# Folding the cross-attention gate into the output-projection weights and the normalised residual, and moving the addition of x into the attention steps

A Trainium2 kernel in raw Bass, reviewed for correctness before it was run.

## The reference

~~~python
import numpy as np
import jax
import jax.numpy as jnp
def _softmax(x, axis=-1):
    return jax.nn.softmax(x, axis=axis)
def _gelu(x):
    return jax.nn.gelu(x, approximate=True)
def _silu(x):
    return jax.nn.silu(x)
def _sigmoid(x):
    return jax.nn.sigmoid(x)
def _layernorm(x, axis=-1, eps=1e-05):
    m = jnp.mean(x, axis=axis, keepdims=True)
    v = jnp.var(x, axis=axis, keepdims=True)
    return (x - m) / jnp.sqrt(v + eps)
def _scatter_add(tgt, idx, src, axis=0):
    return tgt.at[idx].add(src)
def _segment_sum(src, seg, n):
    return jax.ops.segment_sum(src, seg, n)
kernel_name = 'mk_flamingo_gated_d1_seqx_r8_d55453'
def setup_inputs(seed: int=0):
    np.random.seed(seed)
    _w = jnp.asarray
    def _rec_inputs():
        import jax
        import jax.numpy as jnp
        _rk = jax.random.key(seed)
        x = 7.22e-05 + 1 * jax.random.normal(jax.random.fold_in(_rk, 1), (8, 128, 512), jnp.float32)
        _lenS = 128 - jax.random.randint(jax.random.fold_in(_rk, 7), (8,), 0, max(1, 128 // 4) + 1, jnp.int32)
        _lenS2 = 128 - jax.random.randint(jax.random.fold_in(_rk, 8), (8,), 0, max(1, 128 // 4) + 1, jnp.int32)
        _ctx_4096P = jax.random.normal(jax.random.fold_in(_rk, 11), (8, 16, 512), jnp.float32)
        _ctx_4096c = jax.random.dirichlet(jax.random.fold_in(_rk, 511), 0.3 * jnp.ones((16,), jnp.float32), (8, 128))
        _ctx_4096t = jnp.einsum('bsk,bkd->bsd', _ctx_4096c, _ctx_4096P)
        _ctx_4096t = _ctx_4096t * jax.lax.rsqrt(jnp.mean(jnp.square(_ctx_4096t)) + 1e-12) * 0.953939
        ctx_4096 = 4.13588e-05 + 0.999923 * (_ctx_4096t + 0.3 * jax.random.normal(jax.random.fold_in(_rk, 611), (8, 128, 512), jnp.float32))
        _validS = jnp.arange(128)[None, :] < _lenS[:, None]
        _validS2 = jnp.arange(128)[None, :] < _lenS2[:, None]
        _causal = jnp.tril(jnp.ones((128, 128), dtype=bool))
        mask_BxSxS2_bk0 = jnp.logical_not(jnp.broadcast_to(_validS2[:, None, :], (8, 128, 128)))
        _g = jax.random.normal(jax.random.fold_in(_rk, 9001), (2, 1), jnp.float32)
        _g = jnp.sign(_g) * jnp.maximum(jnp.abs(_g), 1.0) + (_g == 0) * 1.0
        g_xattn = _g[0]
        g_ffn = _g[1]
        return (x, ctx_4096, mask_BxSxS2_bk0, g_xattn, g_ffn)
    x, ctx_4096, mask_BxSxS2_bk0, g_xattn, g_ffn = _rec_inputs()
    def _L0_xattn_setup():
        import jax, jax.numpy as jnp
        import numpy as np
        B, LQ, LK, D, H, DH = (2, 128, 128, 512, 32, 128)
        EPS = 1e-05
        def _rmsnorm(x, weight):
            var = jnp.mean(jnp.square(x), axis=-1, keepdims=True)
            return x * jax.lax.rsqrt(var + EPS) * weight
        key = jax.random.key(seed)
        ks = jax.random.split(key, 8)
        scale = 0.02
        return {'hidden_states': jax.random.normal(ks[0], (B, LQ, D), jnp.float32), 'key_value_states': jax.random.normal(ks[1], (B, LK, D), jnp.float32), 'attention_mask': jax.random.randint(ks[2], (B, LQ, LK), 0, 2) > 0, 'position_bias': jax.random.normal(ks[3], (H, LQ, LK), jnp.float32), 'ln_weight': jnp.ones((D,), jnp.float32), 'w_q': jax.random.normal(ks[4], (H * DH, D), jnp.float32) * scale, 'w_k': jax.random.normal(ks[5], (H * DH, D), jnp.float32) * scale, 'w_v': jax.random.normal(ks[6], (H * DH, D), jnp.float32) * scale, 'w_out': jax.random.normal(ks[7], (D, H * DH), jnp.float32) * scale}
    _L0_xattn_all = _L0_xattn_setup()
    _L0_xattn_in = {k: v for k, v in _L0_xattn_all.items() if k in ('position_bias', 'ln_weight', 'w_q', 'w_k', 'w_v', 'w_out')}
    del _L0_xattn_all
    def _L0_ffn_setup():
        import jax, jax.numpy as jnp
        import numpy as np
        SCALING = 32.0 / 16.0
        key = jax.random.key(seed)
        ks = jax.random.split(key, 7)
        B, T, D, O, R, E = (4, 256, 512, 512, 16, 8)
        x = jax.random.normal(ks[0], (B, T, D), dtype=jnp.float32)
        base_W = jax.random.normal(ks[1], (O, D), dtype=jnp.float32) * D ** (-0.5)
        base_b = jax.random.normal(ks[2], (O,), dtype=jnp.float32) * 0.01
        router_W = jax.random.normal(ks[3], (2 * E - 1, D), dtype=jnp.float32) * D ** (-0.5)
        router_b = jax.random.normal(ks[4], (2 * E - 1,), dtype=jnp.float32) * 0.01
        A = jax.random.normal(ks[5], (E, R, D), dtype=jnp.float32) * D ** (-0.5)
        Bm = jax.random.normal(ks[6], (E, O, R), dtype=jnp.float32) * R ** (-0.5)
        assigned_idx = 0
        others = [i for i in range(E) if i != assigned_idx]
        expert_map = jnp.array([assigned_idx] * E + others, dtype=jnp.int32)
        return {'x': x, 'base_W': base_W, 'base_b': base_b, 'router_W': router_W, 'router_b': router_b, 'A': A, 'B': Bm, 'expert_map': expert_map}
    _L0_ffn_all = _L0_ffn_setup()
    _L0_ffn_in = {k: v for k, v in _L0_ffn_all.items() if k in ('base_W', 'base_b', 'router_W', 'router_b', 'A', 'B', 'expert_map')}
    del _L0_ffn_all
    return {'x': x, 'ctx_4096': ctx_4096, 'mask_BxSxS2_bk0': mask_BxSxS2_bk0, 'g_xattn': g_xattn, 'g_ffn': g_ffn, 'L0_xattn_position_bias': _L0_xattn_in['position_bias'], 'L0_xattn_ln_weight': _L0_xattn_in['ln_weight'], 'L0_xattn_w_q': _L0_xattn_in['w_q'], 'L0_xattn_w_k': _L0_xattn_in['w_k'], 'L0_xattn_w_v': _L0_xattn_in['w_v'], 'L0_xattn_w_out': _L0_xattn_in['w_out'], 'L0_ffn_base_W': _L0_ffn_in['base_W'], 'L0_ffn_base_b': _L0_ffn_in['base_b'], 'L0_ffn_router_W': _L0_ffn_in['router_W'], 'L0_ffn_router_b': _L0_ffn_in['router_b'], 'L0_ffn_A': _L0_ffn_in['A'], 'L0_ffn_B': _L0_ffn_in['B'], 'L0_ffn_expert_map': _L0_ffn_in['expert_map']}
def reference(x, ctx_4096, mask_BxSxS2_bk0, g_xattn, g_ffn, L0_xattn_position_bias, L0_xattn_ln_weight, L0_xattn_w_q, L0_xattn_w_k, L0_xattn_w_v, L0_xattn_w_out, L0_ffn_base_W, L0_ffn_base_b, L0_ffn_router_W, L0_ffn_router_b, L0_ffn_A, L0_ffn_B, L0_ffn_expert_map):
    import jax
    import jax.numpy as jnp
    def _L0_xattn_ref(hidden_states, key_value_states, attention_mask, position_bias, ln_weight, w_q, w_k, w_v, w_out):
        import jax, jax.numpy as jnp
        import numpy as np
        B, LQ, LK, D, H, DH = (2, 128, 128, 512, 32, 128)
        EPS = 1e-05
        def _rmsnorm(x, weight):
            var = jnp.mean(jnp.square(x), axis=-1, keepdims=True)
            return x * jax.lax.rsqrt(var + EPS) * weight
        x = _rmsnorm(hidden_states, ln_weight)
        b, lq, _ = x.shape
        lk = key_value_states.shape[1]
        h_q = (x @ w_q.T).reshape(b, lq, H, DH)
        h_k = (key_value_states @ w_k.T).reshape(b, lk, H, DH)
        h_v = (key_value_states @ w_v.T).reshape(b, lk, H, DH)
        score = jnp.einsum('bqhd,bkhd->bhqk', h_q, h_k)
        score = score + position_bias[None]
        m = attention_mask[:, None]
        score = jnp.where(m, score, -jnp.inf)
        score = jax.nn.softmax(score, axis=-1)
        score = jnp.where(m, score, 0.0)
        attn = jnp.einsum('bhqk,bkhd->bqhd', score, h_v).reshape(b, lq, H * DH)
        out = attn @ w_out.T
        return hidden_states + out
    def _L0_ffn_ref(x, base_W, base_b, router_W, router_b, A, B, expert_map):
        import jax, jax.numpy as jnp
        import numpy as np
        SCALING = 32.0 / 16.0
        E = A.shape[0]
        base_out = jnp.einsum('btd,od->bto', x, base_W) + base_b
        logits = jnp.einsum('btd,nd->btn', x, router_W) + router_b
        probs = jax.nn.softmax(logits, axis=-1)
        topk_p, topk_i = jax.lax.top_k(probs, E)
        mapped = expert_map[topk_i]
        onehot = (mapped[..., None] == jnp.arange(E)).astype(x.dtype)
        w = jnp.einsum('btk,btke->bte', topk_p, onehot)
        h = jnp.einsum('btd,erd->bter', x, A)
        lora = jnp.einsum('bter,eor->bto', h * w[..., None], B) * SCALING
        return base_out + lora
    x = x + jnp.tanh(g_xattn[0]) * _L0_xattn_ref(_layernorm(x, axis=-1), ctx_4096, mask_BxSxS2_bk0, L0_xattn_position_bias, L0_xattn_ln_weight, L0_xattn_w_q, L0_xattn_w_k, L0_xattn_w_v, L0_xattn_w_out)
    x = x + jnp.tanh(g_ffn[0]) * _L0_ffn_ref(_layernorm(x, axis=-1), L0_ffn_base_W, L0_ffn_base_b, L0_ffn_router_W, L0_ffn_router_b, L0_ffn_A, L0_ffn_B, L0_ffn_expert_map)
    return x
_drawn_inputs = setup_inputs
def setup_inputs(seed=0):
    import zlib
    import numpy as np
    out = dict(_drawn_inputs(seed))
    spreads = {'L0_xattn_ln_weight': (1.0, 0.2)}
    factors = {'L0_ffn_base_b': 8.0, 'L0_ffn_router_b': 8.0}
    for name, (base, spread) in spreads.items():
        noise = np.random.default_rng([zlib.crc32(name.encode()), seed]).standard_normal(out[name].shape)
        drawn = base * np.exp(spread * noise) if base else spread * noise
        out[name] = jnp.asarray(drawn.astype(out[name].dtype))
    for name, factor in factors.items():
        out[name] = (out[name] * factor).astype(out[name].dtype)
    return out
~~~

## The kernel before

This version passed the check below.

Parts that the change does not touch are left out, as marked.

~~~python
from contextlib import ExitStack
import concourse.bass as bass
from concourse import mybir
F32 = mybir.dt.float32
F32R = mybir.dt.float32r
U8 = mybir.dt.uint8
I32 = mybir.dt.int32
ALU = mybir.AluOpType
ACT = mybir.ActivationFunctionType
AX = mybir.AxisListType
P = 128
B, S, D = 8, 128, 512
H, DH = 32, 128
DC = D // P
HALVES = 2
BH = B // HALVES
TH = BH * S
G = H // 2
UNITS = 4 * G
JOBS = 2 * G
NR, E, R = 15, 8, 16
ER = E * R
RW = ER + 16
LN_EPS = 1e-5
RMS_EPS = 1e-5
LORA_SCALE = 2.0
MASKED = 2.0 ** 100
B11, B21, B12, B22 = 0, 1, 2, 3
X_KEPT = {B11: 0, B21: 1, B22: 2}
T1, T2, T3, T4 = 0, 1, 2, 3
A11, A12, S1, S2, S3, S4, A22, A21 = range(8)
def build(nc, x, ctxT, mask, g_xattn, g_ffn, bias, lnw, wqk, wv, wo, baseT, base_b, loraR, router_b,
          lora_B, expert_map, qk_units, out):
    with ExitStack() as ctx:
        def psum(name, shape):
            return ctx.enter_context(nc.psum_tensor(name, shape, F32))
        def sem(name):
            return ctx.enter_context(nc.semaphore(name))
        def sb(name, shape, dt=F32):
            return ctx.enter_context(nc.sbuf_tensor(name, shape, dt))
# ... lines 41 to 70 left out
        with ExitStack() as first_phase:
            def sb_a(name, shape, dt=F32):
                return first_phase.enter_context(nc.sbuf_tensor(name, shape, dt))
# ... lines 74 to 100 left out
        base_raw = sb("base_raw", [P, DC, D])
        x_again = sb("x_again", [P, BH, D])
        w_loraB_hi, w_loraB_lo = sb("w_loraB_hi", [P, D], F32R), sb("w_loraB_lo", [P, D], F32R)
        v_hi, v_lo = [v_hi0, v_hi1], [v_lo0, v_lo1]
# ... lines 105 to 109 left out
        QP = psum("QP", [P, TH])
# ... lines 111 to 118 left out
        ld_base, ld_lora, ld_loraB = sem("ld_base"), sem("ld_lora"), sem("ld_loraB")
        ld_x2 = [sem("ld_x2A"), sem("ld_x2B")]
        st = [sem(f"st{i}") for i in range(4)]
        stored = [sem("stored0"), sem("stored1")]
        ident_zero, ident_done, consts_done = sem("ident_zero"), sem("ident_done"), sem("consts_done")
        c_hi_done = [sem(f"c_hi_done{k}") for k in range(4)]
        c_lo_done = [sem(f"c_lo_done{k}") for k in range(4)]
        ct_done, xt_done = sem("ct_done"), sem("xt_done")
        t_hi_done = [sem(f"t_hi_done{k}") for k in range(4)]
        t_lo_done = [sem(f"t_lo_done{k}") for k in range(4)]
        s_add, w1_hi, w1_lo, w2_hi, w2_lo = (sem(n) for n in ("s_add", "w1_hi", "w1_lo", "w2_hi", "w2_lo"))
        m_done = {i: sem(f"m{i}_done") for i in range(1, 8)}
        u1_done, u2_done, u3_done = sem("u1_done"), sem("u2_done"), sem("u3_done")
        c11_done, c12_done, c22_done = sem("c11_done"), sem("c12_done"), sem("c22_done")
        unit_hi_done = [sem(f"unit_hi_done{i}") for i in range(4)]
        unit_lo_done = [sem(f"unit_lo_done{i}") for i in range(4)]
        bn_done, stats_done, ms_done = sem("bn_done"), sem("stats_done"), sem("ms_done")
        rstd_done, rms_done = sem("rstd_done"), sem("rms_done")
        hidden_done, xn_done, xt_psum, xev_done = (sem(n) for n in ("hidden_done", "xn_done", "xt_psum", "xev_done"))
        xb_hi_done, xb_lo_done = sem("xb_hi_done"), sem("xb_lo_done")
        tanh_done, mask_done, valid_done = sem("tanh_done"), sem("mask_done"), sem("valid_done")
        wv_hi_done, wv_lo_done = sem("wv_hi_done"), sem("wv_lo_done")
        wo_hi_done, wo_lo_done = sem("wo_hi_done"), sem("wo_lo_done")
        scores_done, pt_done, pv_done = sem("scores_done"), sem("pt_done"), sem("pv_done")
        p_hi_done, a_hi_done, p_lo_done, a_lo_done = (sem(n) for n in (
            "p_hi_done", "a_hi_done", "p_lo_done", "a_lo_done"))
        small_s_done, small_a_done, exp_done = sem("small_s_done"), sem("small_a_done"), sem("exp_done")
        bm_done, bms_done, a_rest_done = sem("bm_done"), sem("bms_done"), sem("a_rest_done")
        s_done, max_done, rinv_done, rscale_done, norm_done = (sem(n) for n in (
            "s_done", "max_done", "rinv_done", "rscale_done", "norm_done"))
        v_done, v_hi_done, v_lo_done = sem("v_done"), sem("v_hi_done"), sem("v_lo_done")
        o_done, acc_done = sem("o_done"), sem("acc_done")
        f_w_hi, f_w_lo = sem("f_w_hi"), sem("f_w_lo")
        f_u, f_x1, f_bn, f_mv = sem("f_u"), sem("f_x1"), sem("f_bn"), sem("f_mv")
        f_stat, f_rstd, f_y = sem("f_stat"), sem("f_rstd"), sem("f_y")
        f_yt, f_yhi, f_ylo = sem("f_yt"), sem("f_yhi"), sem("f_ylo")
        f_rl, f_lg, f_chain, f_exp = sem("f_rl"), sem("f_lg"), sem("f_chain"), sem("f_exp")
        f_hw, f_hwt, f_hwhi, f_hwlo = sem("f_hw"), sem("f_hwt"), sem("f_hwhi"), sem("f_hwlo")
        f_base, f_x1b, f_out, f_tb = sem("f_base"), sem("f_x1b"), sem("f_out"), sem("f_tb")
        block = ctx.enter_context(nc.Block())
        def reached(eng, s, n):
            if not isinstance(n, int) or n > 0:
                eng.wait_ge(s, n)
        def f32(ap):
# ... lines 163 to 168 left out
        X = [flat(Sb)[:, 0:D], flat(Sb)[:, D:2 * D]]
        Y = flat(Ab)[:, 0:D]
        Z = [flat(Ab)[:, D:2 * D], Kb[:, :]]
        xT_bank = [flat(Vb), QP[:, :]]
        ct_raw = [acc[:, 2 * k:2 * k + 2, :] for k in range(4)]
        xt_at = {T1: B11, T3: B12, T2: B22, T4: B21}
        def w_loaded(n):
# ... lines 176 to 190 left out
        RL = [flat(Vb)[:, 0:2 * RW].rearrange("p (i n) -> p i n", i=2),
# ... lines 192 to 194 left out
        FIRST_LATE = 2 * UNITS - B
# ... lines 196 to 199 left out
        LORA_V = 0
        @block.sync
        def _(sp):
# ... lines 203 to 212 left out
            def load_wo(g):
                reached(sp, wo_lo_done, g)
                sp.dma_start(o_raw[:, :, :], wo[g, :, :, :]).then_inc(ld_o, 16)
            def load_bias(g, p):
                reached(sp, bm_done, 4 * g + p - 1)
# ... lines 218 to 230 left out
            for n in range(JOBS + 1):
                if n + 2 < JOBS:
                    load_w(n + 2)
                if n == 1:
                    for k in range(4):
                        sp.wait_ge(t_lo_done[k], 1)
                    for h in range(HALVES):
                        sp.dma_start(acc[:, BH * h:BH * h + BH, :], x[:, BH * h:BH * h + BH, :]).then_inc(ld_x[h], 16)
                if n == 13:
                    sp.wait_ge(xn_done, B)
                    sp.dma_start(row_bc[:, :], base_b.broadcast_to([P, D])).then_inc(ld_bb, 16)
                if n == 19:
# ... lines 243 to 266 left out
            def group(g):
                first, last = (isinstance(g, int) and g == n for n in (0, G - 1))
                for s in range(4):
                    if first and s == 2:
                        for i in range(4):
                            sp.wait_ge(st[i], 16 * JOBS)
                    if not (last and s >= 2):
                        load_unit(4 * g + s + 2, s % 2)
                    if s == 2 and not (isinstance(g, int) and g >= G - 2):
                        load_wv(g + 2)
                    if s == 2 and isinstance(g, int) and g == G - 2:
                        sp.wait_ge(wv_lo_done, G)
                        sp.dma_start(v_raw[:, :, 0:RW], loraR).then_inc(ld_lora, 16)
                    if s == 2 and not last:
                        load_bias(g + 1, 0)
                    if s == 3 and not last:
                        load_wo(g + 1)
                        load_bias(g + 1, 1)
                    if s == 3 and last:
                        sp.wait_ge(wo_lo_done, G)
                        sp.dma_start(o_raw[:, 0, :], lora_B).then_inc(ld_loraB, 16)
                    if first and s == 3:
                        sp.dma_start(base_raw[:, :, :], baseT).then_inc(ld_base, 16)
                        sp.dma_start(x_again[:, :, :], x[:, 0:BH, :]).then_inc(ld_x2[0], 16)
            for g in range(2):
                group(g)
            with sp.Fori(2, G - 2) as g:
                group(g)
            for g in range(G - 2, G):
                group(g)
            sp.wait_ge(f_u, BH)
            sp.dma_start(x_again[:, :, :], x[:, BH:B, :]).then_inc(ld_x2[1], 16)
            for j in range(B):
                sp.wait_ge(f_out, j + 1)
                sp.dma_start(out[:, j, :], out_ring[j % 2]).then_inc(stored[j % 2], 16)
            for done in stored:
                sp.wait_ge(done, 16 * (B // 2))
        @block.gpsimd
        def _(pool):
            pool.memset(ident[:, :], 0.0).then_inc(ident_zero, 1)
            pool.memset(half_neg[:, :], -0.5).then_inc(consts_done, 1)
            pool.iota(eidx[:, :], pattern=[[1, E]], base=0, channel_multiplier=0).then_inc(consts_done, 1)
            pool.wait_ge(ident_zero, 1)
            pool.affine_select(out=ident[:, :], in_=ident[:, :], compare_op=ALU.not_equal, fill=1.0,
                               base=0, pattern=[[-1, P]], channel_multiplier=1).then_inc(ident_done, 1)
            pool.wait_ge(consts_done, 2)
            def context_lo(k):
                pool.wait_ge(c_hi_done[k], 1)
                pool.tensor_tensor(c_lo[:, k, :, :], stage[:, k, :, :], f32(c_hi[:, k, :, :]),
                                   ALU.subtract).then_inc(c_lo_done[k], 1)
# ... lines 317 to 338 left out
            def split_wo_lo(g, q):
                pool.wait_ge(wo_hi_done, g + 1)
                pool.tensor_tensor(o_lo[:, q, :, :], o_raw[:, :, :], f32(o_hi[:, q, :, :]),
                                   ALU.subtract).then_inc(wo_lo_done, 1)
            def bias_and_mask(g, s):
# ... lines 344 to 351 left out
                pool.tensor_tensor(bm[:, :, :], maskneg[:, half * BH:(half + 1) * BH, :],
                                   one.broadcast_to([P, BH, S]), ALU.add).then_inc(bm_done, 1)
            def a_remainder(u, half, p):
                reached(pool, a_lo_done, u)
# ... lines 356 to 359 left out
            def late_low(n, dst, src, hi):
                pool.wait_ge(f_w_hi, n + 1)
                pool.tensor_tensor(dst, src, f32(hi), ALU.subtract).then_inc(f_w_lo, 1)
            def step(g, s, q):
                t = 4 * g + s
                first, last = (isinstance(g, int) and g == n for n in (0, G - 1))
                reached(pool, s_done, t)
                pool.wait_ge(small_s_done, t + 1)
                pool.wait_ge(bm_done, t + 1)
                pool.tensor_tensor(bms[:, :, :], bm[:, :, :], small_s[:, :, :], ALU.add).then_inc(bms_done, 1)
                if not (first and t < 2):
                    a_remainder(t - 2, ((s - 2) % 4) // 2, s % 2)
# ... lines 372 to 422 left out
            for j in range(B):
                if j == 2:
                    late_root(2)
                    late_root(3)
                pool.wait_ge(f_x1, j + 1)
                reached(pool, f_out, j - 1)
                if j < 2:
                    pool.wait_ge(exp_done, UNITS)
                    pool.wait_ge(bms_done, UNITS)
                pool.tensor_tensor(x1b[j % 2], acc[:, j, :], row_bc[:, :], ALU.add).then_inc(f_x1b, 1)
        @block.scalar
        def _(act):
# ... lines 435 to 475 left out
            def c21_hi(n):
                act.wait_ge(m_done[4], n + 1)
                unit_hi(R21, n, X[n % 2])
            def x_evict(j):
                act.wait_ge(xt_psum, j + 1)
                if j == 0:
                    for k in range(4):
                        act.wait_ge(c_lo_done[k], 1)
                act.activation(c_columns(stage, j), xT_bank[j % 2].rearrange("p (c n) -> p c n", c=DC),
                               ACT.Copy).then_inc(xev_done, 1)
            def x_block_hi(k):
                act.wait_ge(t_lo_done[T4], 1)
                act.wait_ge(xev_done, BH * (k // 2 + 1))
                high(x_hi[:, X_KEPT[k], :, :], stage[:, k, :, :], xb_hi_done)
            def x_sum_hi(k, m):
                act.wait_ge(xt_done, {T1: 1, T3: 2, T2: 3, T4: 4}[k])
                act.wait_ge(m_done[m], G)
                high(t_hi[:, k, :, :], stage[:, xt_at[k], :, :], t_hi_done[k])
            def split_wv_hi(g, q):
                act.wait_ge(ld_wv, 16 * (g + 1))
                reached(act, v_done, 4 * g - 4)
                high(v_hi[q][:, :, :], v_raw[:, :, :], wv_hi_done)
            def split_wo_hi(g, q):
                act.wait_ge(ld_o, 16 * (g + 1))
                reached(act, o_done, 8 * g - 8)
                high(o_hi[:, q, :, :], o_raw[:, :, :], wo_hi_done)
            def small_scores(u):
                act.wait_ge(scores_done, u + 1)
                reached(act, bms_done, u)
                if isinstance(u, int) and u == 0:
                    act.wait_ge(c12_done, JOBS)
                act.activation(small_s[:, :, :], Sb[:, :, 1, :], ACT.Copy).then_inc(small_s_done, 1)
            def attention_hi(u, half, p):
                act.wait_ge(pv_done, u + 1)
                high(by_batch(A_hi[:, half, p, :]), Ab[:, :, 0, :], a_hi_done)
            def small_attention(u):
                reached(act, a_rest_done, u)
                act.activation(by_batch(small_a[:, :]), Ab[:, :, 1, :], ACT.Copy).then_inc(small_a_done, 1)
            def exponentials(u):
                act.wait_ge(max_done, u + 1)
                reached(act, norm_done, u)
                for i in range(BH):
                    last = act.activation(p_exp[:, i, :], s_sb[:, i, :], ACT.Exp, bias=negmax[:, i:i + 1],
# ... lines 519 to 529 left out
            def late_high(dst, src):
                high(dst, src, f_w_hi)
            def step(g, s, q):
                t = 4 * g + s
                first, last = (isinstance(g, int) and g == n for n in (0, G - 1))
                if not (first and t < 2):
                    attention_hi(t - 2, ((s - 2) % 4) // 2, s % 2)
                small_scores(t)
                if not (first and t < 2):
                    small_attention(t - 2)
                if not (first and t < 1):
                    probs_hi(t - 1)
                exponentials(t)
# ... lines 543 to 570 left out
            for n in range(1, JOBS + 1):
# ... lines 572 to 591 left out
                if n + 1 < JOBS:
                    last_weights_hi(n + 1)
                c12_hi(n - 1)
                if n == 3:
                    act.wait_ge(ld_gate, 32)
                    act.activation(tgate[:, :], gate[:, :], ACT.Tanh).then_inc(tanh_done, 1)
                if 5 <= n < 5 + B:
                    x_evict(n - 5)
                if n == 9:
                    x_block_hi(B11)
                if n == 10:
                    x_block_hi(B21)
                if n == 13:
                    x_block_hi(B22)
                if n == G - 1:
                    x_sum_hi(T2, 6)
                if n == 23:
                    split_wv_hi(0, 0)
            for g in range(2):
                for s in range(4):
                    step(g, s, g)
            with act.Fori(2, G - 2, 2) as g:
                for q in range(2):
                    for s in range(4):
                        step(g + q, s, q)
            for s in range(4):
                step(G - 2, s, 0)
            for s in range(4):
                step(G - 1, s, 1)
            def y_hi(j):
                act.wait_ge(f_yt, j + 1)
                if j == 0:
                    act.wait_ge(v_done, UNITS)
                high(c_columns(c_hi, j), yT_bank[j % 2].rearrange("p (c n) -> p c n", c=DC), f_yhi)
            def route_exp(h):
                act.wait_ge(f_lg, h + 1)
                act.activation(le[:, :, :], lg[:, :, :], ACT.Exp).then_inc(f_exp, 1)
            def hw_hi(h):
                act.wait_ge(f_hwt, h + 1)
                reached(act, f_base, BH * h)
                high(hwT_hi, Kb[:, :], f_hwhi)
            attention_hi(UNITS - 2, 1, 0)
            small_attention(UNITS - 2)
            y_hi(0)
            y_hi(1)
            y_hi(2)
            y_hi(3)
            act.wait_ge(ld_loraB, 16)
            late_high(w_loraB_hi[:, :], o_raw[:, 0, :])
            probs_hi(UNITS - 1)
            route_exp(0)
            attention_hi(UNITS - 1, 1, 1)
            small_attention(UNITS - 1)
            hw_hi(0)
            for j in range(BH, B):
# ... lines 647 to 650 left out
        def _(dve):
# ... lines 652 to 667 left out
            def weight_sums(n):
                w = w_raw[:, n % 2, :, :]
                dve.wait_ge(ld_w[n % 2], 16 * (n // 2 + 1))
                dve.tensor_tensor(w[:, S1, :], w[:, A21, :], w[:, A22, :], ALU.add).then_inc(s_add, 1)
                dve.tensor_tensor(w[:, S3, :], w[:, A11, :], w[:, A21, :], ALU.subtract).then_inc(s_add, 1)
                dve.wait_ge(s_add, 4 * n + 1)
# ... lines 674 to 679 left out
            def c11(n):
                dve.wait_ge(m_done[2], n + 1)
                dve.wait_ge(u1_done, n + 1)
                reached(dve, unit_lo_done[R11], n)
                dve.tensor_tensor(C11[:, :], Y, U1[:, :], ALU.add).then_inc(c11_done, 1)
            def c22(n):
                dve.wait_ge(m_done[5], n + 1)
                dve.wait_ge(u3_done, n + 1)
                reached(dve, unit_lo_done[R22], n)
                dve.tensor_tensor(C22[:, :], Z[n % 2], U3[:, :], ALU.add).then_inc(c22_done, 1)
            def c12(n):
                dve.wait_ge(m_done[3], n + 1)
                dve.wait_ge(u2_done, n + 1)
                reached(dve, unit_lo_done[R12], n)
                dve.tensor_tensor(C12[:, :], Z[n % 2], U2[:, n % 2, :], ALU.add).then_inc(c12_done, 1)
            def unit_lo(i, n, src):
                dve.wait_ge(unit_hi_done[i], n + 1)
                low(unit_half(i, n, 1), by_batch(src), unit_half(i, n, 0), unit_lo_done[i])
            def layernorm_stats(h):
                dve.wait_ge(ld_x[h], 16)
                for i in range(BH):
                    dve.bn_stats(bn6[:, h, i, :], acc[:, BH * h + i, :]).then_inc(bn_done, 1)
                for i in range(BH):
                    dve.wait_ge(bn_done, 2 * BH * h + i + 1)
                    dve.bn_aggr(mv[:, h, i, :], bn6[:, h, i, :]).then_inc(bn_done, 1)
                dve.wait_ge(bn_done, 2 * BH * (h + 1))
                dve.tensor_scalar(rstd_in[:, h, :], mv[:, h, :, 1], LN_EPS, None, ALU.add).then_inc(stats_done, 1)
            def rms_stats(h):
                dve.wait_ge(rstd_done, h + 1)
                dve.tensor_tensor(rms_in[:, h, :], mv[:, h, :, 1], rstd[:, h, :], ALU.mult).then_inc(ms_done, 1)
                dve.wait_ge(ms_done, h + 1)
                dve.tensor_tensor(rms_in[:, h, :], rms_in[:, h, :], rstd[:, h, :], ALU.mult).then_inc(stats_done, 1)
                dve.wait_ge(stats_done, 3 * h + 2)
                dve.tensor_scalar(rms_in[:, h, :], rms_in[:, h, :], RMS_EPS, None, ALU.add).then_inc(stats_done, 1)
            def normed(j):
                h, i = j // BH, j % BH
# ... lines 716 to 719 left out
                dve.tensor_scalar(acc[:, j, :], acc[:, j, :], mv[:, h, i, 0:1], rstd[:, h, i:i + 1],
                                  ALU.subtract, ALU.mult).then_inc(hidden_done, 1)
                dve.wait_ge(hidden_done, j + 1)
                reached(dve, xt_psum, j - 3)
                dve.scalar_tensor_tensor(out=xn_at[j % BH], in0=acc[:, j, :], scalar=rms_r[:, h, i:i + 1],
                                         in1=row_bc[:, :], op0=ALU.mult, op1=ALU.mult).then_inc(xn_done, 1)
            def x_block_lo(k):
                dve.wait_ge(xb_hi_done, X_KEPT[k] + 1)
# ... lines 728 to 740 left out
            def mask_negative():
                dve.tensor_scalar(maskneg[:, :, :], mask8[:, :, :], 1.0, MASKED, ALU.subtract,
                                  ALU.mult).then_inc(mask_done, 1)
            chained = [0]
            def tick(ins):
# ... lines 746 to 748 left out
            def gated_base_b():
                dve.wait_ge(ld_bb, 16)
                dve.wait_ge(tanh_done, 1)
                dve.tensor_scalar(row_bc[:, :], row_bc[:, :], tgate[:, 1:2], None, ALU.mult).then_inc(f_tb, 1)
            def router_constants():
                dve.wait_ge(ld_small, 32)
# ... lines 755 to 757 left out
                for e in range(E):
                    ins = dve.tensor_scalar(onehot[:, e, :], emap_f[:, :], eidx_f[:, e:e + 1], LORA_SCALE,
                                            ALU.is_equal, ALU.mult)
                tick(ins)
            def scores(u):
                reached(dve, exp_done, u)
                dve.wait_ge(bms_done, u + 1)
                dve.tensor_tensor(s_sb[:, :, :], Sb[:, :, 0, :], bms[:, :, :], ALU.add).then_inc(s_done, 1)
                dve.wait_ge(s_done, u + 1)
                dve.tensor_reduce(negmax[:, :], s_sb[:, :, :], AX.X, ALU.max, negate=True).then_inc(max_done, 1)
            def attention_lo(u, half, p):
                dve.wait_ge(a_rest_done, u + 1)
                dve.tensor_tensor(by_batch(A_lo[:, half, p, :]), Ab[:, :, 0, :], by_batch(a_rest[:, :]),
                                  ALU.add).then_inc(a_lo_done, 1)
            def normalise(u, half):
                dve.wait_ge(exp_done, u + 1)
                dve.reciprocal(rinv[:, :], rowsum[:, :]).then_inc(rinv_done, 1)
                dve.wait_ge(rinv_done, u + 1)
                dve.tensor_tensor(rscale[:, :], rinv[:, :], valid[:, half * BH:(half + 1) * BH],
                                  ALU.mult).then_inc(rscale_done, 1)
                dve.wait_ge(rscale_done, u + 1)
                reached(dve, pt_done, u)
                scale = rscale[:, :].rearrange("p (b o) -> p b o", o=1).broadcast_to([P, BH, S])
                dve.tensor_tensor(p_norm[:, :, :], p_exp[:, :, :], scale, ALU.mult).then_inc(norm_done, 1)
            def probs_lo(u):
                dve.wait_ge(p_hi_done, u + 1)
                low(P_hl[:, :, 1, :], by_batch(QP[:, :]), P_hl[:, :, 0, :], p_lo_done)
            def v_piece_lo(v, i):
                dve.wait_ge(v_hi_done, v + 1)
                low(V_lo[:, 2 * i:2 * i + 2, :], Vb[:, :, :], V_hi[:, 2 * i:2 * i + 2, :], v_lo_done)
            def add_out(n, j, bank):
                dve.wait_ge(o_done, n + 1)
                dve.tensor_tensor(acc[:, j, :], bank[:, :], acc[:, j, :], ALU.add).then_inc(acc_done, 1)
            def step(g, s, q):
                t = 4 * g + s
                first, last = (isinstance(g, int) and g == n for n in (0, G - 1))
                if not first:
                    add_out(2 * t - 8, (2 * s) % B, Ob)
                scores(t)
                if not (first and t < 2):
                    attention_lo(t - 2, ((s - 2) % 4) // 2, s % 2)
                if not (first and t < 1):
                    probs_lo(t - 1)
                if not first:
                    add_out(2 * t - 7, (2 * s + 1) % B, Kb)
                if not (last and s == 3):
                    v_piece_lo(t + 1, (s + 1) % 4)
                normalise(t, s // 2)
            weight_sums(0)
            context_lo(B11)
            first_weights_lo(0)
            context_lo(B21)
            context_sum(T1, B12, B11, 0)
            context_sum(T2, B22, None, 1)
            weight_sums(1)
# ... lines 813 to 849 left out
                    x_block_lo(B11)
                if n == 11:
                    x_block_lo(B21)
                if n == 14:
                    x_block_lo(B22)
                    x_sum(T1, B12, B11, 0)
                    x_sum(T3, B22, B12, 1)
                if n == 15:
                    x_sum(T2, B22, B11, 2)
                    x_sum(T4, B21, B22, 3)
                if n == 18:
                    gated_base_b()
                    router_constants()
                c12(n - 1)
                unit_lo(R12, n - 1, C12[:, :])
                if n == G:
                    x_sum_lo(T3)
                    x_sum_lo(T4)
            for g in range(2):
                for s in range(4):
                    step(g, s, g)
            with dve.Fori(2, G - 2, 2) as g:
                for q in range(2):
                    for s in range(4):
                        step(g + q, s, q)
            for s in range(4):
                step(G - 2, s, 0)
            def x_plus_gated(j):
                dve.wait_ge(acc_done, 2 * UNITS - 2 * B + j + 1)
                if j % BH == 0:
                    dve.wait_ge(ld_x2[j // BH], 16)
                    dve.wait_ge(tanh_done, 1)
                dve.scalar_tensor_tensor(out=acc[:, j, :], in0=acc[:, j, :], scalar=tgate[:, 0:1],
                                         in1=x_again[:, j % BH, :], op0=ALU.mult, op1=ALU.add).then_inc(f_u, 1)
            for s in range(4):
                step(G - 1, s, 1)
                if s == 1:
                    for j in range(BH):
                        x_plus_gated(j)
            def x1(j):
                dve.wait_ge(o_done, FIRST_LATE + j + 1)
                dve.wait_ge(f_u, j + 1)
                dve.scalar_tensor_tensor(out=acc[:, j, :], in0=late_banks[j], scalar=tgate[:, 0:1],
                                         in1=acc[:, j, :], op0=ALU.mult, op1=ALU.add).then_inc(f_x1, 1)
            def x1_spread(j):
                dve.wait_ge(f_x1, j + 1)
                dve.bn_stats(bn6[:, j // BH, j % BH, :], acc[:, j, :]).then_inc(f_bn, 1)
            def x1_stats(j):
                dve.wait_ge(f_bn, j + 1)
                dve.bn_aggr(mv[:, j // BH, j % BH, :], bn6[:, j // BH, j % BH, :]).then_inc(f_mv, 1)
            def x1_tile(j):
                x1(j)
                x1_spread(j)
            def x1_pair_stats(r):
                x1_stats(2 * r)
                x1_stats(2 * r + 1)
                dve.wait_ge(f_mv, 2 * r + 2)
                h, pair = r // 2, slice(2 * (r % 2), 2 * (r % 2) + 2)
                dve.tensor_scalar(rstd_in[:, h, pair], mv[:, h, pair, 1], LN_EPS, None, ALU.add).then_inc(f_stat, 1)
            def y(j):
                h, i = j // BH, j % BH
                if i % 2 == 0:
                    dve.wait_ge(f_rstd, j // 2 + 1)
                reached(dve, f_yt, j - 1)
                dve.tensor_scalar(y_ring[:, j % 2, :], acc[:, j, :], mv[:, h, i, 0:1], rstd[:, h, i:i + 1],
                                  ALU.subtract, ALU.mult).then_inc(f_y, 1)
            def y_lo(j):
                dve.wait_ge(f_yhi, j + 1)
                low(c_columns(c_lo, j), yT_bank[j % 2].rearrange("p (c n) -> p c n", c=DC),
                    c_columns(c_hi, j), f_ylo)
            def logits(h):
                for k in range(2):
                    dve.wait_ge(f_rl, 2 * h + k + 1)
                    bc = rb_bc[:, :].rearrange("p (a n) -> p a n", a=1).broadcast_to([P, 2, NR])
                    tick(dve.tensor_tensor(lg[:, 2 * k:2 * k + 2, :], RL[k][:, :, ER:ER + NR], bc, ALU.add))
                tick(dve.tensor_reduce(lmax[:, :], lg[:, :, :], AX.X, ALU.max))
                top = lmax[:, :].rearrange("p (b o) -> p b o", o=1).broadcast_to([P, BH, NR])
                dve.tensor_tensor(lg[:, :, :], lg[:, :, :], top, ALU.subtract).then_inc(f_lg, 1)
            def route(h):
                dve.wait_ge(f_exp, h + 1)
                tick(dve.tensor_reduce(lsum[:, :], le[:, :, :], AX.X, ALU.add))
                tick(dve.reciprocal(lrec[:, :], lsum[:, :]))
                inv = lrec[:, :].rearrange("p (b o) -> p b o", o=1).broadcast_to([P, BH, NR])
                tick(dve.tensor_tensor(probs[:, :, :], le[:, :, :], inv, ALU.mult))
                for i in range(BH):
                    ins = dve.max(top8[:, i, :], probs[:, i, :])
# ... lines 936 to 941 left out
                one = onehot[:, :, :].rearrange("p (a e) n -> p a e n", a=1).broadcast_to([P, BH, E, NR])
                tick(dve.tensor_tensor(picked, sel, one, ALU.mult))
                tick(dve.tensor_reduce(we[:, :, :], picked, AX.X, ALU.add))
                reached(dve, f_hwt, h)
                dve.wait_ge(pt_done, UNITS)
                for i in range(BH):
                    w = we[:, i, :].rearrange("p (e o) -> p e o", o=1).broadcast_to([P, E, R])
                    ins = dve.tensor_tensor(hw[:, i, :].rearrange("p (e r) -> p e r", e=E),
                                            RL[i // 2][:, i % 2, 0:ER].rearrange("p (e r) -> p e r", e=E), w, ALU.mult)
                ins.then_inc(f_hw, 1)
            def hw_lo(h):
                dve.wait_ge(f_hwhi, h + 1)
                low(hwT_lo, Kb[:, :], hwT_hi, f_hwlo)
            def result(j):
                dve.wait_ge(f_base, j + 1)
                dve.wait_ge(f_x1b, j + 1)
                reached(dve, stored[j % 2], 16 * (j // 2))
                dve.scalar_tensor_tensor(out=out_ring[j % 2], in0=base_bank[j % BH], scalar=tgate[:, 1:2],
                                         in1=x1b[j % 2], op0=ALU.mult, op1=ALU.add).then_inc(f_out, 1)
            x1_tile(0)
            x1_tile(1)
            x1_pair_stats(0)
            attention_lo(UNITS - 2, 1, 0)
            x1_tile(2)
            y(0)
            y(1)
            x1_tile(3)
            x1_pair_stats(1)
            y_lo(0)
            y_lo(1)
            y(2)
            y(3)
            y_lo(2)
            y_lo(3)
            for j in range(BH, B):
                x_plus_gated(j)
            probs_lo(UNITS - 1)
            logits(0)
            route(0)
            attention_lo(UNITS - 1, 1, 1)
            hw_lo(0)
            x1_tile(4)
            x1_tile(5)
            x1_pair_stats(2)
            x1_tile(6)
            y(4)
            y(5)
            x1_tile(7)
            x1_pair_stats(3)
            y_lo(4)
            y(6)
            y_lo(5)
            y(7)
            result(0)
# ... lines 996 to 1006 left out
        def _(pe):
# ... lines 1008 to 1011 left out
            def blocks(bank, n, a, m_hi, m_lo, fresh, done):
                for c in range(2):
                    cols = slice(c * DH, (c + 1) * DH)
                    hi, lo, first = w_hi[:, n % 2, a, cols], w_lo[:, n % 2, a, cols], fresh and c == 0
                    pe.matmul(bank, lo, m_hi[:, c, :], start=first, stop=False, skip_group_check=not fresh)
                    pe.matmul(bank, hi, m_lo[:, c, :], start=False, stop=False, skip_group_check=not fresh)
                    last = pe.matmul(bank, hi, m_hi[:, c, :], start=False, stop=c == 1, skip_group_check=not fresh)
# ... lines 1019 to 1062 left out
            def x_transpose(j):
                if j == 0:
                    pe.wait_ge(ident_done, 1)
                pe.wait_ge(xn_done, j + 1)
                reached(pe, xev_done, j - 1)
                for c in range(DC):
# ... lines 1069 to 1133 left out
            def y_transpose(j):
                pe.wait_ge(f_y, j + 1)
                reached(pe, f_ylo, j - 1)
                if j == 0:
                    pe.wait_ge(p_lo_done, UNITS - 1)
                if j == 1:
                    pe.wait_ge(acc_done, FIRST_LATE)
                if j == BH:
                    pe.wait_ge(f_x1, B)
                for c in range(DC):
                    last = pe.transpose(yT_bank[j % 2][:, c * P:(c + 1) * P], y_ring[:, j % 2, c * P:(c + 1) * P],
                                        ident[:, :])
                last.then_inc(f_yt, 1)
            def step(g, s, q):
                t = 4 * g + s
                first, last = (isinstance(g, int) and g == n for n in (0, G - 1))
                scores(t, g, s)
                if last and s == 3:
                    out_tile(FIRST_LATE - 1, g - 1, 7, 1 - q, Kb[:, :])
                    transpose_probs(t - 1)
                    late_out(0)
                    pe.wait_ge(v_lo_done, UNITS)
                    late_out(1)
                    apply_probs(t - 1, 1, 0, 4 * g + 4)
# ... lines 1158 to 1204 left out
            def lora_and_router(h, k):
                pe.wait_ge(f_w_lo, 3)
                reached(pe, f_hw, h)
                if h == 0:
                    pe.wait_ge(f_x1, BH)
                for i in (2 * k, 2 * k + 1):
                    j = BH * h + i
# ... lines 1212 to 1217 left out
            def base(j):
                i = j % BH
                pe.wait_ge(f_w_lo, 2)
                if j == 0:
                    pe.wait_ge(s_done, UNITS)
                    pe.wait_ge(small_s_done, UNITS)
                if j == 2:
                    pe.wait_ge(a_lo_done, UNITS)
                reached(pe, f_out, j - BH + 1)
                for c in range(DC):
# ... lines 1228 to 1250 left out
            hw_transpose(0)
            pe.wait_ge(p_lo_done, UNITS)
            late_out(4)
            pe.wait_ge(f_hwlo, 1)
# ... lines 1255 to 1277 left out
_INPUTS = ["x", "ctxT", "mask", "g_xattn", "g_ffn", "bias", "lnw", "wqk", "wv", "wo", "baseT", "base_b",
           "loraR", "router_b", "lora_B", "expert_map"]
def kernel(x, ctx_4096, mask_BxSxS2_bk0, g_xattn, g_ffn, L0_xattn_position_bias, L0_xattn_ln_weight,
# ... lines 1281 to 1315 left out
    args = [nc.dram_tensor(n, given[n].shape, mybir.dt.from_np(given[n].dtype), kind="ExternalInput").ap()
            for n in _INPUTS]
    args.append(nc.dram_tensor("qk_units", (UNITS, P, 2, 2 * TH), F32, kind="Internal").ap())
    args.append(nc.dram_tensor("out", (P, B, D), F32, kind="ExternalOutput").ap())
# ... lines 1320 to 1323 left out
~~~

## The change

The kernel used to multiply the accumulated attention output by tanh(g_xattn) and add x at its end, inside the last group for tiles 0 to 3 and after it for tiles 4 to 7. This version has ScalarE scale each loaded `wo` block and each normalised `acc` tile by `tgate[:, 0:1]` beforehand. `acc` then accumulates values that are already gated, and x becomes a plain add. The adds are spread over the steps of group 1 (tiles 0 to 3) and group G-2 (tiles 4 to 7), which shortens the Vector work between the last attention unit and the second layernorm.

~~~diff
--- before.py
+++ after.py
@@ -137,8 +137,9 @@
         hidden_done, xn_done, xt_psum, xev_done = (sem(n) for n in ("hidden_done", "xn_done", "xt_psum", "xev_done"))
         xb_hi_done, xb_lo_done = sem("xb_hi_done"), sem("xb_lo_done")
         tanh_done, mask_done, valid_done = sem("tanh_done"), sem("mask_done"), sem("valid_done")
         wv_hi_done, wv_lo_done = sem("wv_hi_done"), sem("wv_lo_done")
+        wo_gated, gated_done = sem("wo_gated"), sem("gated_done")
         wo_hi_done, wo_lo_done = sem("wo_hi_done"), sem("wo_lo_done")
         scores_done, pt_done, pv_done = sem("scores_done"), sem("pt_done"), sem("pv_done")
         p_hi_done, a_hi_done, p_lo_done, a_lo_done = (sem(n) for n in (
             "p_hi_done", "a_hi_done", "p_lo_done", "a_lo_done"))
@@ -284,8 +285,11 @@
                         load_bias(g + 1, 1)
                     if s == 3 and last:
                         sp.wait_ge(wo_lo_done, G)
                         sp.dma_start(o_raw[:, 0, :], lora_B).then_inc(ld_loraB, 16)
+                    if isinstance(g, int) and g == G - 2 and s == 0:
+                        sp.wait_ge(f_u, BH)
+                        sp.dma_start(x_again[:, :, :], x[:, BH:B, :]).then_inc(ld_x2[1], 16)
                     if first and s == 3:
                         sp.dma_start(base_raw[:, :, :], baseT).then_inc(ld_base, 16)
                         sp.dma_start(x_again[:, :, :], x[:, 0:BH, :]).then_inc(ld_x2[0], 16)
             for g in range(2):
@@ -293,10 +297,8 @@
             with sp.Fori(2, G - 2) as g:
                 group(g)
             for g in range(G - 2, G):
                 group(g)
-            sp.wait_ge(f_u, BH)
-            sp.dma_start(x_again[:, :, :], x[:, BH:B, :]).then_inc(ld_x2[1], 16)
             for j in range(B):
                 sp.wait_ge(f_out, j + 1)
                 sp.dma_start(out[:, j, :], out_ring[j % 2]).then_inc(stored[j % 2], 16)
             for done in stored:
@@ -490,14 +492,23 @@
             def x_sum_hi(k, m):
                 act.wait_ge(xt_done, {T1: 1, T3: 2, T2: 3, T4: 4}[k])
                 act.wait_ge(m_done[m], G)
                 high(t_hi[:, k, :, :], stage[:, xt_at[k], :, :], t_hi_done[k])
+            def gated(j):
+                act.wait_ge(xn_done, j + 1)
+                act.wait_ge(tanh_done, 1)
+                act.activation(acc[:, j, :], acc[:, j, :], ACT.Identity,
+                               scale=tgate[:, 0:1]).then_inc(gated_done, 1)
             def split_wv_hi(g, q):
                 act.wait_ge(ld_wv, 16 * (g + 1))
                 reached(act, v_done, 4 * g - 4)
                 high(v_hi[q][:, :, :], v_raw[:, :, :], wv_hi_done)
             def split_wo_hi(g, q):
                 act.wait_ge(ld_o, 16 * (g + 1))
+                act.wait_ge(tanh_done, 1)
+                act.activation(o_raw[:, :, :], o_raw[:, :, :], ACT.Identity,
+                               scale=tgate[:, 0:1]).then_inc(wo_gated, 1)
+                act.wait_ge(wo_gated, g + 1)
                 reached(act, o_done, 8 * g - 8)
                 high(o_hi[:, q, :, :], o_raw[:, :, :], wo_hi_done)
             def small_scores(u):
                 act.wait_ge(scores_done, u + 1)
@@ -606,8 +617,10 @@
                 if n == G - 1:
                     x_sum_hi(T2, 6)
                 if n == 23:
                     split_wv_hi(0, 0)
+                if G < n <= G + B:
+                    gated(n - G - 1)
             for g in range(2):
                 for s in range(4):
                     step(g, s, g)
             with act.Fori(2, G - 2, 2) as g:
@@ -790,8 +803,10 @@
                 dve.tensor_tensor(acc[:, j, :], bank[:, :], acc[:, j, :], ALU.add).then_inc(acc_done, 1)
             def step(g, s, q):
                 t = 4 * g + s
                 first, last = (isinstance(g, int) and g == n for n in (0, G - 1))
+                if first and s == 3:
+                    dve.wait_ge(gated_done, B)
                 if not first:
                     add_out(2 * t - 8, (2 * s) % B, Ob)
                 scores(t)
                 if not (first and t < 2):
@@ -864,34 +879,33 @@
                 unit_lo(R12, n - 1, C12[:, :])
                 if n == G:
                     x_sum_lo(T3)
                     x_sum_lo(T4)
-            for g in range(2):
-                for s in range(4):
-                    step(g, s, g)
+            def plus_x(j, added):
+                dve.wait_ge(ld_x2[j // BH], 16)
+                dve.wait_ge(acc_done, added)
+                dve.tensor_tensor(acc[:, j, :], acc[:, j, :], x_again[:, j % BH, :], ALU.add).then_inc(f_u, 1)
+            for s in range(4):
+                step(0, s, 0)
+            for s in range(4):
+                step(1, s, 1)
+                plus_x(s, s + 1)
+            dve.wait_ge(f_u, BH)
             with dve.Fori(2, G - 2, 2) as g:
                 for q in range(2):
                     for s in range(4):
                         step(g + q, s, q)
             for s in range(4):
+                dve.wait_ge(f_u, BH + s)
                 step(G - 2, s, 0)
-            def x_plus_gated(j):
-                dve.wait_ge(acc_done, 2 * UNITS - 2 * B + j + 1)
-                if j % BH == 0:
-                    dve.wait_ge(ld_x2[j // BH], 16)
-                    dve.wait_ge(tanh_done, 1)
-                dve.scalar_tensor_tensor(out=acc[:, j, :], in0=acc[:, j, :], scalar=tgate[:, 0:1],
-                                         in1=x_again[:, j % BH, :], op0=ALU.mult, op1=ALU.add).then_inc(f_u, 1)
+                plus_x(BH + s, (2 * G - 4) * BH + (B if s == 3 else BH + s + 1))
+            dve.wait_ge(f_u, B)
             for s in range(4):
                 step(G - 1, s, 1)
-                if s == 1:
-                    for j in range(BH):
-                        x_plus_gated(j)
             def x1(j):
                 dve.wait_ge(o_done, FIRST_LATE + j + 1)
-                dve.wait_ge(f_u, j + 1)
-                dve.scalar_tensor_tensor(out=acc[:, j, :], in0=late_banks[j], scalar=tgate[:, 0:1],
-                                         in1=acc[:, j, :], op0=ALU.mult, op1=ALU.add).then_inc(f_x1, 1)
+                dve.wait_ge(acc_done, FIRST_LATE - B + j + 1)
+                dve.tensor_tensor(acc[:, j, :], late_banks[j], acc[:, j, :], ALU.add).then_inc(f_x1, 1)
             def x1_spread(j):
                 dve.wait_ge(f_x1, j + 1)
                 dve.bn_stats(bn6[:, j // BH, j % BH, :], acc[:, j, :]).then_inc(f_bn, 1)
             def x1_stats(j):
@@ -972,10 +986,8 @@
             y(2)
             y(3)
             y_lo(2)
             y_lo(3)
-            for j in range(BH, B):
-                x_plus_gated(j)
             probs_lo(UNITS - 1)
             logits(0)
             route(0)
             attention_lo(UNITS - 1, 1, 1)
~~~

## The check

The check is the build for the chip, then a run in the instruction-level simulator with its race detector on. The run must end, and the outputs must be finite and agree with the reference within bounds. The ways it can end:

A. it passes
B. a data race: two accesses to the same memory (SBUF, PSUM or DRAM) that nothing orders, a PSUM bank conflict among them
C. a semaphore race: a wait that different increments can meet, or an increment or clear that is not ordered with a wait and can change what the wait sees
D. deadlock or hang: instructions wait on each other for ever, whether the build finds the cycle, the simulator stops, or the run times out
E. NaN or inf turns up in an output or on the way
F. wrong values: finite, but they differ from the reference by more than the check allows
G. a read of memory that was never written or still holds another tile's data, or an access out of bounds
H. the build refuses the kernel: no space, an operand or instruction that the hardware rules do not allow, or a check of the builder such as low-precision accumulation
I. the chip stops the program with an error

## The review, before the run

The constants are G = 16, B = 8, BH = 4, UNITS = 64 and FIRST_LATE = 120.

**Waits on `acc_done` (least trusted).** In the code shown, only `add_out` increments `acc_done`. Each `step(g, s)` with g ≥ 1 makes two calls, `add_out(2 * t - 8, ...)` and `add_out(2 * t - 7, ...)`. After tile n the count is therefore n + 1.

Two places fit the reading that nothing else adds to it. PE's `pe.wait_ge(acc_done, FIRST_LATE)` must mean exactly 120 adds. The old `x_plus_gated` waited for 113 to 116 right after step (15, 1), where the count is 116.

- Group 1: after step (1, s) the count is 2s + 2. `plus_x(s, s + 1)` waits for 1 to 4, and tile j = s has already been added. This is safe.
- Group 14: 13 groups have finished, so the count enters at 104. Step (14, 0) has t = 56 and adds n = 104 and 105, which leaves 106.
- Next comes `plus_x(BH + s, (2 * G - 4) * BH + (B if s == 3 else BH + s + 1))` with s = 0. The value is 28 · 4 + 5 = 117.

Counts 107 to 120 can only come from later `add_out` calls on the same Vector queue, behind this wait. `dve.wait_ge(acc_done, added)` therefore never passes.

PE, ScalarE and GpSimd then starve on `s_done`, `max_done` and `acc_done`. SP stalls on buffers that are never released.

Tiles 4, 5 and 6 were last added in group 13, so counts 101, 102 and 103 would have sufficed. Tile 7 needs 112. Both arms of the conditional give 8 at s = 3, so the special case changes nothing. Even a base of 104 would ask for 109 with only 106 present. No hidden call is likely to rescue it, because the exact waits that passed before fit just these adds.

**`gated_done`.** `gated(j)` runs at n = 17 to 24, giving 8 increments. Vector waits for B in step (0, 3), before the first `add_out`. `gated` waits on `xn_done`, so both the hidden write and the last ungated read are finished. Safe.

**`o_raw`.** The load waits on `wo_lo_done`, and ScalarE waits on `ld_o`. The in-place scale is followed by `act.wait_ge(wo_gated, g + 1)`, and GpSimd reads after `wo_hi_done`. There is one increment per group. The later `lora_B` load goes straight to `late_high`, so it is not gated. Safe.

**`tanh_done`.** It is set once at n == 3 on ScalarE, well before `gated`. The calls to `split_wo_hi` are not shown, but they belong with the attention steps.

**`x_again`.** The first load is issued in group 0 at s == 3, and `plus_x` waits on `ld_x2[0]`. The second load waits `f_u` ≥ 4, which is reached in group 1, so moving it into group 14 overwrites nothing in use. Safe.

**Same-engine order on `acc`.** `plus_x` in group 1 is followed by `dve.wait_ge(f_u, BH)` before group 2 rewrites tiles 0 to 3. In group 14, `f_u` ≥ BH + s precedes each step, and `f_u` ≥ B precedes group 15. `x1` waits for 113 + j, which matches n = 112 + j. These are ordered.

**Operands.** `ACT.Identity` with a [P, 1] fp32 `scale` is legal; the ScalarE page of the Trainium skill (ScalarE: Activation LUTs) allows per-partition pointer scale. The in-place shapes match. Two more semaphores stay under the 256 on the core, of which some are reserved.

**Numerics.** tanh(g)·(hidden + attn·Woᵀ) + x is the same algebra, and the gate is applied before the hi/lo split. Values would agree if the run ended.

The failure needs no particular data or timing. Vector stops in group 14 after step 0, on `acc_done` 106 against 117. No earlier race was found.

Chances: A 2, B 2, C 1, D 92, E 0, F 1, G 1, H 1, I 0.

Forecast: D.

## The result

The version deadlocked.

~~~text
DeadlockException: Deadlock detected!
simulate(): machine quiescent with 6 timeline(s) still parked — deadlock:
  core 0 I-1029: parked on SemWait { wait: SyncWait { sync_type: semaphore, id: 210, ant_name: Some("s_done"), wait_mode: sem_ge_imm, wait_value: Some(58), wait_reg: None }, receive_overhead_ns: 8 }
  core 0 I-2526: parked on SemWait { wait: SyncWait { sync_type: semaphore, id: 211, ant_name: Some("max_done"), wait_mode: sem_ge_imm, wait_value: Some(58), wait_reg: None }, receive_overhead_ns: 4 }
  core 0 I-4100: parked on SemWait { wait: SyncWait { sync_type: semaphore, id: 219, ant_name: Some("acc_done"), wait_mode: sem_ge_imm, wait_value: Some(117), wait_reg: None }, receive_overhead_ns: 7 }
  core 0 I-4102: parked on DeviceAcquire { device: Engine { engine: DVE, component: WAIT_STAGE }, role: OTHER, parts: DeviceParts { mask: 65535, mode: 0 } }
  core 0 I-528: parked on SemWait { wait: SyncWait { sync_type: semaphore, id: 197, ant_name: Some("scores_done"), wait_mode: sem_ge_imm, wait_value: Some(59), wait_reg: None }, receive_overhead_ns: 0 }
  core 0 I-7488: parked on SemWait { wait: SyncWait { sync_type: semaphore, id: 219, ant_name: Some("acc_done"), wait_mode: sem_ge_imm, wait_value: Some(107), wait_reg: None }, receive_overhead_ns: 12 }
  Core 0: DVE waits for an instruction of its own.
  The program has branches, so an instruction said to be still to come may never run.
  Core 0: DVE is stuck at I-4100 (TensorTensor, kernel.py:886): acc_done (Sem219) is 106 and must be >= 117. DVE I-4103 (TensorTensor, kernel.py:803) would add 1, but comes 2 instructions after this wait, on the same engine; 13 more instructions would add to it.
  Core 0: SP is stuck at I-528 (DMACopy, kernel.py:267): scores_done (Sem197) is 58 and must be >= 59. PE I-7517 (Matmult, kernel.py:1132) would add 1, but comes 25 instructions after I-7488, where PE is stuck; 5 more instructions would add to it.
  Core 0: PE is stuck at I-7488 (EventSemaphore, just before kernel.py:1021): acc_done (Sem219) is 106 and must be >= 107. DVE I-4103 (TensorTensor, kernel.py:803) would add 1, but comes 2 instructions after I-4100, where DVE is stuck; 13 more instructions would add to it.
  Core 0: PL is stuck at I-1029 (EventSemaphore, just before kernel.py:371): s_done (Sem210) is 57 and must be >= 58. DVE I-4106 (TensorTensor, kernel.py:778) would add 1, but comes 4 instructions after I-4100, where DVE is stuck; 6 more instructions would add to it.
[cut]
~~~

## The repair

A later version passed the same check. Against the failing version:

~~~diff
--- before.py
+++ after.py
@@ -891,19 +891,19 @@
                 plus_x(s, s + 1)
             dve.wait_ge(f_u, BH)
             with dve.Fori(2, G - 2, 2) as g:
                 for q in range(2):
                     for s in range(4):
                         step(g + q, s, q)
             for s in range(4):
                 dve.wait_ge(f_u, BH + s)
                 step(G - 2, s, 0)
-                plus_x(BH + s, (2 * G - 4) * BH + (B if s == 3 else BH + s + 1))
+                plus_x(BH + s, B * (G - 2) if s == 3 else B * (G - 4) + BH + s + 1)
             dve.wait_ge(f_u, B)
             for s in range(4):
                 step(G - 1, s, 1)
             def x1(j):
                 dve.wait_ge(o_done, FIRST_LATE + j + 1)
                 dve.wait_ge(acc_done, FIRST_LATE - B + j + 1)
                 dve.tensor_tensor(acc[:, j, :], late_banks[j], acc[:, j, :], ALU.add).then_inc(f_x1, 1)
             def x1_spread(j):
                 dve.wait_ge(f_x1, j + 1)
~~~

## Why

The fault is one argument on Vector, in the loop over group G-2: `plus_x(BH + s, (2 * G - 4) * BH + (B if s == 3 else BH + s + 1))`. `plus_x` turns it into `dve.wait_ge(acc_done, added)`.

**What the counter means.** `add_out(n, j, bank)` adds 1 to `acc_done`. `step(g, s)` with g ≥ 1 calls it for n = 2t − 8 and 2t − 7, where t = 4g + s. So n = 8(g − 1) + j, and the add to tile j in group g brings the count to 8(g − 1) + j + 1.

**What was asked.** With G = 16 and BH = 4, the base `(2 * G - 4) * BH` is 112. That is the count after the whole of group 14. At s = 0 the argument is 112 + 5 = 117.

**What was there.** Groups 1 to 13 give 13 · 8 = 104. `step(14, 0)` adds n = 104 and 105, giving 106. The tool prints the same: "acc_done (Sem219) is 106 and must be >= 117".

**Order in the queue.** The waiter, `plus_x(4, 117)`, stands after `step(14, 0)` and before `step(14, 1)`. The 117th increment is n = 116, the first `add_out` of `step(15, 2)`, six steps later on the same engine. The nearest one, I-4103, is n = 106 in `step(14, 1)`, also behind the wait. Vector therefore waits for itself, and the tool says so: "DVE waits for an instruction of its own." I-4103 and its "13 more instructions" make 14 increments, and 106 + 14 = 120. No increment comes from anywhere else.

**The other engines follow.** PE wants `acc_done` ≥ 107, which is n = 106. GpSimd wants `s_done` ≥ 58, but Vector has run `scores` for t = 0 to 56, which is 57. The wait on `max_done` ≥ 58 is the one in `exponentials(57)`. SP wants `scores_done` ≥ 59, whose next increment lies behind PE's stop.

**The repair.** It changes only this argument, to `B * (G - 2) if s == 3 else B * (G - 4) + BH + s + 1`.

| s | tile | count on arrival | failing target | repaired target |
|---|---|---|---|---|
| 0 | 4 | 106 | 117 | 101 |
| 1 | 5 | 108 | 118 | 102 |
| 2 | 6 | 110 | 119 | 103 |
| 3 | 7 | 112 | 120 | 112 |

For s = 0 to 2 the tile was last added in group 13, because `step(14, s)` adds tiles 2s and 2s + 1, which are 0 to 5, and tile 4 + s is not yet among those done when its `plus_x` runs. Tile 7 is added in `step(14, 3)` itself, so it needs 112. Each new target is exactly the count of the latest earlier add to that tile, so the ordering on `acc` is kept. This cures the fault rather than hiding it.

Since the repair touches no other line, the rest of the change passed the check as it stood: the gating on ScalarE, `gated_done`, the scaled `o_raw`, the moved `x_again` load and the group 1 adds.

**Not settled.** The run stops at s = 0. That the targets 118 to 120 would also have stuck follows from the table, but was not run.

## On a chip

It would hang on a chip too, by the code: the increment that would satisfy the wait stands behind it in the Vector engine's own queue, which the Trainium skill's page "TensorE: Matmul & The Clock Gate" calls strict FIFO. The skill's page "Debugging Trainium Hangs" lists an unsatisfiable set of semaphore waits as a cause of kernel hangs. No chip run is shown.

## The review in hindsight

The review was right in letter, line and numbers. The deciding step was to evaluate the argument at s = 0 as "28 · 4 + 5 = 117" and set it beside the count of 106 after `step(14, 0)`, then to place the missing increments "on the same Vector queue, behind this wait". The tool printed both numbers.

It also closed the way out that hidden lines might offer. It argued from PE's wait on `FIRST_LATE` and from the old 113 to 116 waits that no other increment exists, and the tool's 14 remaining increments confirm this.

Its replacement counts, 101, 102, 103 and 112, are the repair's own targets. The areas it marked safe passed unchanged in the repaired version.

## What to carry to other kernels

When an add is moved to an earlier place in a step loop, recompute each absolute semaphore target for the new place. Write down the count on arrival and the count of the last write that the new instruction depends on; the target must not be below the second if the wait is to order the two, and, where only the waiting engine's own queue increments the counter, it must not exceed the first. If an engine waits on a counter that only its own queue increments, any target above the count already issued is a deadlock with no timing involved. Test every arm of a conditional target with real numbers: here both arms gave 8 at s = 3, and the base already counted a group that had not finished.
